# A change to a kernel

A Trainium2 kernel in raw Bass. Each change is traced through the code before it is run; then its result is given, and at the end why.

## The inputs

The reference program's inputs, by name, type and shape:

~~~text
x: float32 [4, 256, 256]
ctx_512: float32 [4, 256, 64]
L0_xattn_W0: float32 [8, 64, 32]
L0_xattn_a_self0: float32 [8, 32]
L0_xattn_a_neigh0: float32 [8, 32]
L0_xattn_b0: float32 [8, 32]
L0_xattn_W1: float32 [8, 256, 32]
L0_xattn_a_self1: float32 [8, 32]
L0_xattn_a_neigh1: float32 [8, 32]
L0_xattn_b1: float32 [8, 32]
L0_ffn_w_router: float32 [256, 8]
L0_ffn_w_gate: float32 [8, 256, 512]
L0_ffn_w_up: float32 [8, 256, 512]
L0_ffn_w_down: float32 [8, 512, 256]
L1_xattn_Wq: float32 [64, 64]
L1_xattn_Wk: float32 [64, 64]
L1_xattn_gamma_raw: float32 []
L1_ffn_ln1_w: float32 [256]
L1_ffn_ln2_w: float32 [256]
L1_ffn_Wq: float32 [256, 4096]
L1_ffn_Wk: float32 [256, 512]
L1_ffn_Wv: float32 [256, 512]
L1_ffn_Wo: float32 [4096, 256]
L1_ffn_Wr: float32 [256, 32]
L1_ffn_expert_bias: float32 [32]
L1_ffn_Wg: float32 [32, 256, 128]
L1_ffn_Wu: float32 [32, 256, 128]
L1_ffn_Wd: float32 [32, 128, 256]
L1_ffn_Wsg: float32 [256, 128]
L1_ffn_Wsu: float32 [256, 128]
L1_ffn_Wsd: float32 [128, 256]
~~~

## The kernel

This version passes the check below. Parts that the changes do not touch are left out, as marked.

~~~python
from contextlib import ExitStack
import numpy as np
import concourse.bass as bass
from concourse import mybir
P = 128
B, N, D = 4, 256, 256
T = B * N // P
NT = N // P
HC = D // P
FC = 64
GH, GO = 8, 32
E0, I0, K0 = 8, 512, 2
E1, I1, K1 = 32, 128, 8
TOPK = int(N * 0.3)
NH, KV, HD = 32, 4, 128
REP = NH // KV
EPS = 1e-5
# ... lines 18 to 23 left out
RING = 6
O_RING = 6
# ... lines 26 to 36 left out
X = mybir.AxisListType.X
def split_product(pe, out, lhs, rhs, first, last):
    pe.matmul(out, lhs[0], rhs[0], start=first, stop=False)
    pe.matmul(out, lhs[0], rhs[1], start=False, stop=False)
    return pe.matmul(out, lhs[1], rhs[0], start=False, stop=last)
def bcast(ap, where, count):
    return ap.unsqueeze(where).to_broadcast(
        list(ap.shape[:where]) + [count] + list(ap.shape[where:]))
class Chain:
    def __init__(self, eng, sem):
        self.eng, self.sem, self.n = eng, sem, 0
    def link(self, ins):
        self.n += 1
        ins.then_inc(self.sem, 1)
        self.eng.wait_ge(self.sem, self.n)
# ... lines 52 to 65 stand in the diff
          Wg, Wu, Wd, ident_in, ind_in, rope_q, rope_k, causal_in, before_in, out):
    with ExitStack() as ctx:
        def sb(name, shape, dt=F32):
            return ctx.enter_context(nc.sbuf_tensor(name, shape, dt))
        def sem(name):
            return ctx.enter_context(nc.semaphore(name))
        bank = [ctx.enter_context(nc.psum_tensor(f"bank{i}", [P, 512], F32)) for i in range(8)]
        xs = sb("xs", [P, T, D])
        actT = sb("actT", [P, HC, B * N])
        norm = sb("norm", [P, T, D])
        kv = sb("kv", [P, 2, B * N])
        ident = sb("ident", [P, P])
        stats = sb("stats", [P, T, 6])
        mv = sb("mv", [P, T, 2])
        sd = sb("sd", [P, T])
        rstd = sb("rstd", [P, T])
        mv3 = sb("mv3", [P, T, 2])
        sd3 = sb("sd3", [P, 2, T])
# ... lines 84 to 89 stand in the diff
        rk = sb("rk", [P, 2, N])
        causal = sb("causal", [P, 2 * P])
        wqk = sb("wqk", [FC, 2, FC])
        sim = sb("sim", [P, T, N])
        x3 = sim
# ... lines 95 to 97 left out
        route = sb("route", [P, 6, T, E1])
        rcol = sb("rcol", [P, 4, T])
        padded = sb("padded", [P, T, 16])
        kept = sb("kept", [P, T, 16])
        rtop = sb("rtop", [P, T, 8])
        wt1 = sb("wt1", [P, E1 + 1, T])
        wr0 = sb("wr0", [P, HC, E0])
        wr1 = sb("wr1", [P, HC, E1])
        eb = sb("eb", [P, E1])
# ... lines 107 to 115 left out
        early = ctx.enter_context(ExitStack())
        def sb_early(name, shape, dt=F32):
# ... lines 118 to 151 left out
        def sb_sparse(name, shape, dt=F32):
            return sparse.enter_context(nc.sbuf_tensor(name, shape, dt))
# ... lines 154 to 156 left out
        hid = sb_sparse("hid", [P, 2, I0])
        yg = sb_sparse("yg", [P, 3, D])
        sb_sparse("ahead", [P, 2 * HC * (REP + 1) * HD])
        before = sb_sparse("before", [P, P + TILES])
# ... lines 161 to 168 left out
        last = sb_sparse("last", [P, 2, T])
        slot = sb_sparse("slot", [P, K0, T], I32)
        w_tok = sb_sparse("w_tok", [P, K0, T])
# ... lines 172 to 191 stand in the diff
        gathered = ctx.enter_context(ExitStack())
        ytok = gathered.enter_context(nc.sbuf_tensor("ytok", [P, K0, T, D], F32))
        gathered.close()
        wo_r = sb("wo_r", [P, 2, 2, REP, D], F32R)
# ... lines 196 to 199 left out
        pmin = sb("pmin", [P, 4, 2])
        psum_ = sb("psum_", [P, 4, 2])
# ... lines 202 to 207 stand in the diff
        down_w = sb("down_w", [P, 2, I1 // P, D])
        x_rows = nc.dram_tensor("x_rows", (TILES * P, D), F32, kind="Internal").ap()
        y_rows = nc.dram_tensor("y_rows", (TILES * P, D), F32, kind="Internal").ap()
        S = {n: sem(n) for n in (
# ... lines 212 to 223 left out
            "adj_bias", "z_ready", "z_copied", "z_rest", "z_pool", "z_dve", "edge_done", "alpha_done", "alphaT_ready",
            "alphaT_act", "alphaT_dve", "av_done", "g_norm", "g_max", "g_exps", "g_elu",
# ... lines 226 to 232 stand in the diff
            "s_ready", "s_shift", "p_exp", "p_inv", "p_norm", "pT_ready", "pT_copied",
            "o_ready", "o_high", "o_copied", "o_used", "wo_added", "nought_set",
            "out_done")}
        expert_in = {1: (S["moe_in0"], S["moe_in1"])}
        mix = {
            1: dict(E=E1 + 1, IC=I1 // P, scale=1.0, wt=wt1, gu=S["gu1"], silu=S["silu1"],
                    hid=S["hid1"], down=S["down1"], acc=S["acc1"], whi=S["whi1"], wlo=S["wlo1"],
                    hidf=S["hidf1"], hidh=S["hidh1"], src=(Wg, Wu, Wd)),
# ... lines 241 to 261 left out
        Q_BANK, S_BANK, PT_BANK, O_BANK, W_BANK = bank[0:2], bank[2:4], bank[4], bank[5], bank[6:8]
        BLOCKS = 2 * KV
        BU = 2 * REP
        AU = BLOCKS * BU
        JOBS = REP + 2
# ... lines 267 to 272 stand in the diff
        def job_in(k, lag=0):
            n = next((n for n in range(BLOCKS * JOBS) if n // JOBS * BU + JOB_AT[n % JOBS] == k - lag), None)
            return None if n is None else (n, *divmod(n, JOBS))
# ... lines 276 to 388 left out
        def _(pe):
# ... lines 390 to 495 left out
            def turn_norm(which, w=None):
                for t in range(T + 2):
                    if t < T:
                        pe.wait_ge(S["norm_done"], which * T + t + 1)
                        if which * T + t >= 2:
                            pe.wait_ge(S["normT_copied"], which * T + t - 1)
                        for c in range(HC):
                            mm = pe.transpose(bank[t % 2][:, c * P:c * P + P], norm[:, t, c * P:c * P + P], ident[:])
                        mm.then_inc(S["normT_ready"], 1)
                    if w is not None and t >= 2:
                        E = w.shape[2]
                        pe.wait_ge(S["normT_copied"], which * T + t - 1)
                        for c in range(HC):
                            mm = pe.matmul(bank[2][:, (t - 2) * E:(t - 1) * E], actT[:, c, (t - 2) * P:(t - 1) * P],
# ... lines 510 to 554 stand in the diff
                pe.wait_ge(S["before_in"], 16)
                pe.wait_ge(S["chosen_done"], 1)
                pe.matmul(bank[3][:, 0:T * E0], before[:, 0:P], marks, start=True, stop=False)
# ... lines 558 to 562 left out
            def sparse_mixture():
                GB, UB, XB, HB, YB = bank[0:2], bank[2:4], bank[4], bank[5], bank[6:8]
# ... lines 565 to 596 left out
                def down(j):
                    pe.wait_ge(S["hgT_copied"], j + 1)
                    if j >= 2:
                        pe.wait_ge(S["y_copied"], j - 1)
                    for c in range(I0 // P):
                        mm = pe.matmul(YB[j % 2][:, 0:D], hgT[:, j % 2, c, :], flat_w[:, bass.ds(ats[j] + (2 * GU + c * D), D)],
                                       start=c == 0, stop=c == I0 // P - 1)
                    mm.then_inc(S["y_ready"], 1)
# ... lines 605 to 635 left out
            def attention():
# ... lines 637 to 689 left out
                def project_out(u):
                    blk, g, half, r, b2 = unit_of(u)
# ... lines 692 to 694 left out
                    if r == 0 and blk >= 1:
                        pe.wait_ge(S["wo_added"], 2 * (blk - 1) + b2 + 1)
                    if u < 2:
                        pe.wait_ge(S["normT_copied"], 2 * T)
# ... lines 699 to 707 left out
                for k in range(FIRST, END):
                    if 0 <= k - 2 < AU:
                        turn(k - 2)
                    if 0 <= k + 1 < AU:
# ... lines 712 to 717 stand in the diff
                        project_out(k - 5)
                    for t in {-1: (4, 5), 1: (6, 7)}.get(k, ()):
# ... lines 720 to 723 left out
            turn_norm(0, wr0)
            rank_slots()
            sparse_mixture()
            symmetric()
# ... lines 728 to 735 stand in the diff
            def roots(src, scale):
                act.activation(sd[:], src, ACT.Sqrt, bias=eps[:, 0:1], scale=scale).then_inc(S["sd_done"], 1)
            def graph_attention():
                FEAT, ZB, PTB = bank[0], bank[2:4], bank[4:6]
                def copy_z(k):
# ... lines 741 to 743 left out
                    act.activation(alpha[:, k % RING, :], ZB[k % 2][:], ACT.Copy, scale=NEG if k % 2 else 1.0).then_inc(S["z_copied"], 1)
                def copy_features(r):
                    act.wait_ge(S["feat_ready"], NT * (r + 1))
                    act.activation(feat[r % 2].rearrange("p u c -> p (u c)"), FEAT[:], ACT.Copy
                                   ).then_inc(S["feat_copied"], 1)
                def exps(k):
                    act.wait_ge(S["edge_done"], k + 1)
                    for nt in range(NT):
                        ins = act.activation(alpha[:, k % RING, nt * N:nt * N + N], alpha[:, k % RING, nt * N:nt * N + N],
                                             ACT.Exp, bias=edge_min[:, k % RING, nt:nt + 1], scale=-1.0)
                    ins.then_inc(S["alpha_done"], 1)
                def copy_T(k):
# ... lines 756 to 759 left out
                    act.activation(alphaT[:, j % 2, k % QUAD].rearrange("p m n -> p (m n)"), PTB[k % 2][:],
                                   ACT.Copy).then_inc(S["alphaT_act"], 1)
# ... lines 762 to 769 left out
                for k in range(LAST):
# ... lines 771 to 776 left out
                    if (j := quad_at(k, 1)) is not None:
# ... lines 778 to 810 stand in the diff
                    act.wait_ge(S["xg_turned"], j + 1)
                    if j >= 2:
                        act.wait_ge(S["up_ready"], j - 1)
                    act.activation(xgT[:, j % 2].rearrange("p c n -> p (c n)"), XB[:, j % 2 * D:j % 2 * D + D], ACT.Copy
                                   ).then_inc(S["xgT_copied"], 1)
                def gates(j):
                    act.wait_ge(S["gate_ready"], j + 1)
                    if j >= 2:
                        act.wait_ge(S["hid_done"], j - 1)
                    act.activation(gact[:, j % 2, :], GB[j % 2][:], ACT.Silu, scale=0.5).then_inc(S["gact_done"], 1)
                def copy_hidden(j):
# ... lines 822 to 824 left out
                    act.activation(hgT[:, j % 2].rearrange("p c n -> p (c n)"), HB[:], ACT.Copy).then_inc(S["hgT_copied"], 1)
                def copy_out(j):
# ... lines 827 to 829 left out
                    act.activation(yg[:, j % 3, :], YB[j % 2][:, 0:D], ACT.Copy).then_inc(S["y_copied"], 1)
                copy_rows(0)
                for j in range(TILES + 1):
                    if j < TILES:
                        gates(j)
                    if j >= 1:
                        copy_hidden(j - 1)
                    if j + 1 < TILES:
# ... lines 838 to 848 stand in the diff
                    ins = act.activation(actT[:, c, t * P:t * P + P], src[:, c * P:c * P + P],
                                         ACT.Copy, scale=lnw[:, which - 1, c:c + 1])
                ins.then_inc(S["normT_copied"], 1)
            def roots_in(b):
                sl = slice(NT * b, NT * b + NT)
                act.wait_ge(S["tok_var"], b + 1)
                act.activation(sd[:, sl], mv[:, sl, 1], ACT.Sqrt, bias=eps[:, 0:1]).then_inc(S["tok_sd"], 1)
            def roots_out(b):
                sl = slice(NT * b, NT * b + NT)
# ... lines 858 to 868 left out
            def attention():
# ... lines 870 to 903 left out
                for k in range(FIRST, END):
# ... lines 905 to 920 left out
                    if k == -3:
# ... lines 922 to 927 stand in the diff
            for j in range(2):
                for half in range(2):
                    act.wait_ge(S["qk_ready"], 2 * j + half + 1)
                    act.activation(qkT[:, j, 512 * half:512 * half + 512], bank[2 * j + half][0:FC, :], ACT.Copy
                                   ).then_inc(S["qk_copied"], 1)
            for t in range(T):
                act.wait_ge(S["sim_ready"], t + 1)
                act.activation(sim[:, t, :], bank[4 + t % 4][:, 0:N], ACT.Copy).then_inc(S["sim_copied"], 1)
                act.wait_ge(S["sim_copied"], t + 1)
                act.activation(sig[:, t, :], sim[:, t, :], ACT.Sigmoid, scale=1.0 / 16).then_inc(S["sig_done"], 1)
# ... lines 938 to 942 left out
            act.wait_ge(S["rmax_done"], 1)
            act.activation(route[:, 0, :, 0:E0], route[:, 0, :, 0:E0], ACT.Exp).then_inc(S["rexp_done"], 1)
# ... lines 945 to 949 left out
            for b in range(2):
                roots_out(b)
                for t in range(NT * b, NT * b + NT):
# ... lines 953 to 969 stand in the diff
                both = adj[:, b].rearrange("p u n -> p (u n)")
                pool.tensor_scalar(both, both, 1.0, MASK, ALU.add, ALU.mult).then_inc(S["adj_bias"], 1)
            bias(0)
            for k in range(ALL):
                if k % 2:
# ... lines 975 to 977 left out
                    pool.tensor_scalar(rest[:], alpha[:, k % RING, :], 1.0 / NEG - 1.0, 0.0, ALU.mult, ALU.min
                                       ).then_inc(S["z_rest"], 1)
                    pool.wait_ge(S["z_rest"], k // 2 + 1)
                    pool.tensor_tensor(alpha[:, k % RING, :], alpha[:, k % RING, :], rest[:], ALU.add
# ... lines 982 to 1003 stand in the diff
                for t in range(T):
                    pool.indirect_dma_start(
                        out=x_rows, out_offset=bass.IndirectOffsetOnAxis(ap=slot[:, k, t:t + 1], axis=0),
                        in_=norm[:, t, :], in_offset=None).then_inc(S["rows_out"], 16)
            def low_weights(g, p):
                n = len(WQK_PARTS) * g + p + 1
                src = wk_g[:] if p == 0 else wq_g[:, :, 2 * HD * (p - 1):2 * HD * p]
# ... lines 1011 to 1016 stand in the diff
                                   wo_r[:, g % 2, 0, 2 * p:2 * p + 2].bitcast(F32), ALU.subtract).then_inc(S["wo_lo"], 1)
            def sines(n, blk, i):
# ... lines 1019 to 1025 left out
                pool.tensor_tensor(rot_s[:, m % 2].rearrange("p (b n) -> p b n", b=2),
                                   swap[:, m % 2].rearrange("p (b n) -> p b n", b=2),
                                   bcast(tab[:, 1, :], 1, 2), ALU.mult).then_inc(S["q_sin"], 1)
            for p in range(len(WQK_PARTS)):
                low_weights(0, p)
            for par in range(3):
                pool.wait_ge(S[f"y_out{par}"], 16 * len(range(par, TILES, 3)))
            for t in range(T):
                for k in range(K0):
                    pool.indirect_dma_start(
                        out=ytok[:, k, t, :], out_offset=None, in_=y_rows,
                        in_offset=bass.IndirectOffsetOnAxis(ap=slot[:, k, t:t + 1], axis=0)).then_inc(S[f"tok_in{t}"], 16)
            pool.wait_ge(S["att_in"], 48)
            for k in range(FIRST, END):
                if (q := job_in(k, 1)) is not None:
                    sines(*q)
                if (part := wqk_part_in(k)) is not None:
# ... lines 1043 to 1049 stand in the diff
            def statistics(src):
                for t in range(T):
                    dve.bn_stats(stats[:, t, :], src[:, t, :])
                chain.link(dve.engine_nop())
                for t in range(T):
                    ins = dve.bn_aggr(mv[:, t, :], stats[:, t, :])
                ins.then_inc(S["rstd_done"], 1)
            def inverses(n):
                dve.wait_ge(S["sd_done"], n + 1)
                chain.link(dve.reciprocal(rstd[:], sd[:]))
# ... lines 1060 to 1158 left out
            def router0():
# ... lines 1160 to 1163 left out
                dve.tensor_tensor(R(0), logits, bcast(rcol[:, 0, :], 2, E0), ALU.subtract).then_inc(S["rmax_done"], 1)
# ... lines 1165 to 1196 left out
                chain.link(dve.tensor_tensor(ends[:], bcast(before[:, P:P + TILES], 2, E0), bcast(end, 1, TILES), ALU.is_ge))
                chain.link(dve.tensor_reduce(owner[:], ends[:], X, ALU.add))
                dve.tensor_scalar(w_at[:], owner[:], float(E0 - 1), float(WROW), ALU.min, ALU.mult).then_inc(S["owner_done"], 1)
                for k, test in enumerate((ALU.is_equal, ALU.not_equal)):
# ... lines 1201 to 1223 stand in the diff
                    chain.link(dve.tensor_copy(work[:], sim[:, t, :]))
                chain.link(dve.max(top8[:], work[:]))
                if r < rounds:
                    chain.link(dve.match_replace(work[:], top8[:], work[:], -3.0e38))
                else:
                    dve.scalar_tensor_tensor(sig[:, t, :], sim[:, t, :], top8[:, TOPK % 8 - 1:TOPK % 8], sig[:, t, :],
                                             ALU.is_ge, ALU.mult).then_inc(S["sig_kept"], 1)
            def sparse_mixture():
                UB = bank[2:4]
                steps = TOPK // 8 + 1
                each = -(-T * steps // TILES)
                for j in range(TILES):
# ... lines 1236 to 1239 left out
                    dve.tensor_tensor(hid[:, j % 2, :], gact[:, j % 2, :], UB[j % 2][:], ALU.mult).then_inc(S["hid_done"], 1)
                    for n in range(each * j, min(each * j + each, T * steps)):
                        keep_top(*divmod(n, steps))
            def split_activations(n, half):
                cols = slice(512 * half, 512 * half + 512)
                dve.wait_ge(S["normT_copied"], n * T + (half + 1) * (T // 2))
                dve.tensor_copy(actT_r[:, 0, :, cols], actT[:, :, cols]).then_inc(S["actT_hi"], 1)
# ... lines 1247 to 1295 stand in the diff
                        ins = layer_norm_tile(norm[:, t, :], t, src)
                    else:
                        ins = dve.tensor_scalar(norm[:, t, :], xs[:, t, :], rstd[:, t:t + 1], None, ALU.mult)
                    ins.then_inc(S["norm_done"], 1)
                    if which == 0 and t >= 1:
                        copy_norm(which, t - 1)
                if which == 0:
                    copy_norm(which, T - 1)
            def copy_norm(which, t):
                dve.wait_ge(S["normT_ready"], which * T + t + 1)
                dve.tensor_copy(actT[:, :, t * P:t * P + P], bank[t % 2][:, 0:D].rearrange("p (c n) -> p c n", c=HC)
                                ).then_inc(S["normT_copied"], 1)
# ... lines 1308 to 1319 left out
            def gather(b):
                sl, ts = tiles_of(b)
# ... lines 1322 to 1372 left out
            def attention():
# ... lines 1374 to 1442 left out
                for k in range(FIRST, END):
# ... lines 1444 to 1466 left out
                        normalise_rows(3)
                    if k == 3:
# ... lines 1469 to 1474 stand in the diff
            dve.wait_ge(S["x_in"], 16)
            statistics(xs)
            inverses(0)
# ... lines 1478 to 1483 left out
            dve.wait_ge(S["sig_done"], T)
            sparse_mixture()
# ... lines 1486 to 1500 stand in the diff
    a = {k: np.asarray(v) for k, v in inputs.items()}
    flat = lambda name: a[name].reshape(-1)
    heads_last = lambda w: np.transpose(w, (1, 0, 2)).reshape(w.shape[1], -1)
# ... lines 1504 to 1511 left out
    before = np.zeros((P, P + TILES), np.float32)
# ... lines 1513 to 1544 left out
~~~

## The check

Each version is built for the chip and then run in the instruction-level simulator with its race detector on. The run must end, and the outputs must be finite and agree with the reference within bounds. A version can fail by a data race, a semaphore race, a deadlock, NaN or inf, wrong values, a read of memory that it has not written, or a refusal by the build. The simulator fills memory that was never written with NaN and refuses most reads of bytes that still belong to an earlier tile.

## Change 1, to the kernel above

~~~diff
--- before.py
+++ after.py
@@ -52,14 +52,16 @@
     def restart(self):
         self.eng.sem_clear(self.sem)
         self.n = 0
+EARLY = ((0, 0), (1, 0), (2, 0), (0, 1), (1, 1), (2, 1), (3, 0), (3, 1))
+AHEAD = 3
 def expert_steps(eng, steps, body):
-    body(0, 0)
-    body(1, 1)
-    turns = (steps - 3) // 4
+    for s in range(AHEAD, len(EARLY)):
+        body(s, s % 4)
+    turns = (steps - len(EARLY) - 1) // 4
     with eng.Fori(0, turns) as i:
         for m in range(4):
-            body(i * 4 + (2 + m), (2 + m) % 4)
-    for s in range(2 + 4 * turns, steps):
+            body(i * 4 + (len(EARLY) + m), m)
+    for s in range(len(EARLY) + 4 * turns, steps):
         body(s, s % 4)
 def build(nc, x, ctxT, W0, W1, a_self0, a_neigh0, a_self1, a_neigh1, b01,
           w_router, w_gate, w_up, w_down, WqT, WkT, gamma, ln1, ln2, Wq, Wk, Wv, Wo, Wr, ebias,
@@ -84,6 +86,7 @@
         rstd3 = sb("rstd3", [P, 2, T])
         blend = sb("blend", [P, 2, T])
         eps = sb("eps", [P, 2])
+        minus_half = sb("minus_half", [P, NT])
         sq = sb("sq", [P, D])
         lnw = sb("lnw", [P, 2, HC])
         rq = sb("rq", [P, 2, N])
@@ -172,20 +175,24 @@
         sparse.close()
         actT_r = sb("actT_r", [P, 2, HC, B * N], F32R)
         parts = ctx.enter_context(ExitStack())
-        def sb_parts(name, shape):
-            return parts.enter_context(nc.sbuf_tensor(name, shape, F32R))
+        def sb_parts(name, shape, dt=F32R):
+            return parts.enter_context(nc.sbuf_tensor(name, shape, dt))
         gate_r = sb_parts("gate_r", [P, 2, 2, HC, I1])
         up_r = sb_parts("up_r", [P, 2, 2, HC, I1])
         down_r = sb_parts("down_r", [P, 2, 2, I1 // P, D])
         hidT = sb_parts("hidT", [P, 2, 2, I1 // P, 512])
+        gate_0 = sb_parts("gate_0", [P, 2, HC, I1])
+        up_0 = sb_parts("up_0", [P, 2, HC, I1])
+        down_0 = sb_parts("down_0", [P, 2, I1 // P, D])
+        silu = sb_parts("silu", [P, 2, 512], F32)
+        hidf = sb_parts("hidf", [P, 2, 512], F32)
         parts.close()
         wqk_r = sb("wqk_r", [P, 2, 2, HC, (REP + 1) * HD], F32R)
         swap = sb("swap", [P, 2, 512])
         resting = ctx.enter_context(ExitStack())
         def sb_resting(name, shape):
             return resting.enter_context(nc.sbuf_tensor(name, shape, F32))
-        silu = sb_resting("silu", [P, 2, 512])
-        hidf = sb_resting("hidf", [P, 2, 512])
+        sb_resting("below", [P, 2 * O_RING // 3, 512])
         norm_b = sb_resting("norm_b", [P, T // 2, D])
         resting.close()
         o_ring = sb("o_ring", [P, O_RING, 2, N], F32R)
@@ -202,6 +209,9 @@
         pinv = sb("pinv", [P, 4, 2])
         probT = sb("probT", [P, 2, 3 * P])
         nought = sb("nought", [P, 2 * D], BF16)
+        norm2 = sb("norm2", [P, T // 2, D])
+        ms = sb("ms", [P, T])
+        rms = sb("rms", [P, T])
         wo_g = sb("wo_g", [P, REP, D])
         gate_w = sb("gate_w", [P, 2, HC, I1])
         up_w = sb("up_w", [P, 2, HC, I1])
@@ -226,7 +236,7 @@
             "x1_ready", "x1_added",
             "rstd_done", "norm_done", "normT_ready", "normT_copied",
             "aT_ready", "aT_used", "tok_var", "tok_sd", "x3_var", "x3_sd",
-            "logit_ready", "rexp_done", "rmax_done",
+            "logit_ready", "rexp_done", "rmax_done", "sq_done", "ms_done", "rms_done", "norm2_done", "norm2T_ready",
             "gu1", "silu1", "hid1", "down1", "acc1", "whi1", "wlo1", "hidf1", "hidh1", "actT_hi", "actT_lo",
             "wqk_hi", "wqk_lo", "wo_hi", "wo_lo",
             "q_ready", "q_swapped", "q_taken", "q_sin", "q_rot",
@@ -267,6 +277,17 @@
         JOB_AT = (-7, -6, -4, -3, -1, 1, 2, 4, 5, 7)
         FIRST, END = JOB_AT[0], AU + 7
         WQK_PARTS = [slice(0, HD)] + [slice(HD + 2 * HD * p, 3 * HD + 2 * HD * p) for p in range(REP // 2)]
+        def placed(s, mod):
+            if isinstance(s, int) and s < len(EARLY):
+                e, half = EARLY[s]
+                if e in (0, 3):
+                    return half, (gate_0, up_0, down_0)
+                return half, tuple(w[:, e % 2] for w in (gate_r, up_r, down_r))
+            return mod % 2, tuple(w[:, mod // 2] for w in (gate_r, up_r, down_r))
+        def turn2_bank(t):
+            return (Q_BANK[0], Q_BANK[1], bank[1], bank[3])[t // 2][:, t % 2 * D:t % 2 * D + D]
+        def logit_bank(half):
+            return (Q_BANK[0] if half == 0 else bank[6])[:, 0:T // 2 * E1].rearrange("p (t e) -> p t e", t=T // 2)
         def unit_of(u):
             blk, rem = divmod(u, BU)
             return (blk, blk // 2, blk % 2) + divmod(rem, 2)
@@ -510,45 +531,79 @@
                                            w[:, c, :], start=c == 0, stop=c == HC - 1)
                 if w is not None:
                     mm.then_inc(S["logit_ready"], 1)
-            def mixture(which):
-                m = mix[which]
-                IC, steps = m["IC"], 2 * m["E"]
-                GB, UB, DB = bank[0:2], bank[2:4], bank[4:8]
-                def gate_up(s, mod):
-                    half, par = mod % 2, mod // 2
-                    if half == 0:
-                        pe.wait_ge(m["wlo"], 3 * (s // 2) + 3 if isinstance(s, int) else (s // 2) * 3 + 3)
-                    for ic in range(IC):
-                        q = s * IC + ic
-                        if not isinstance(s, int) or q >= 2:
-                            pe.wait_ge(m["hid"], q - 1)
-                        qp = (mod * IC + ic) % 2
-                        for dst, w in ((GB[qp], gate_r), (UB[qp], up_r)):
-                            for c in range(HC):
-                                mm = split_product(
-                                    pe, dst[:], [w[:, par, j, c, ic * P:ic * P + P] for j in range(2)],
-                                    [actT_r[:, j, c, half * 512:half * 512 + 512] for j in range(2)],
-                                    c == 0, c == HC - 1)
-                        mm.then_inc(m["gu"], 1)
-                def down(s, mod):
-                    pe.wait_ge(m["hid"], s * IC + IC)
-                    if not isinstance(s, int) or s >= 2:
-                        pe.wait_ge(m["acc"], s * 2 - 2)
-                    for j in range(4):
-                        for ic in range(IC):
-                            mm = split_product(
-                                pe, DB[2 * (mod % 2) + j // 2][:, j % 2 * D:j % 2 * D + D],
-                                [hidT[:, mod % 2, r, ic, j * P:j * P + P] for r in range(2)],
-                                [down_r[:, mod // 2, r, ic, :] for r in range(2)], ic == 0, ic == IC - 1)
-                        if j % 2 == 1:
-                            mm.then_inc(m["down"], 1)
+            GB, UB, DB = bank[0:2], bank[2:4], bank[4:8]
+            def gate_up(s, mod):
+                m = mix[1]
+                half, (gw, uw, dw) = placed(s, mod)
+                if isinstance(s, int) and s < 6:
+                    if s < AHEAD:
+                        pe.wait_ge(m["wlo"], 3 * s + 3)
+                    if s == 0:
+                        pe.wait_ge(S["actT_lo"], 3)
+                        pe.wait_ge(S["rexp_done"], 2)
+                    if s < 2:
+                        pe.wait_ge(S["s_shift"], AU - 1 + s)
+                    if s == AHEAD:
+                        pe.wait_ge(S["actT_lo"], 4)
+                elif half == 0:
+                    pe.wait_ge(m["wlo"], 3 * (s // 2) + 3 if isinstance(s, int) else (s // 2) * 3 + 3)
+                if not isinstance(s, int) or s >= 2:
+                    pe.wait_ge(m["hid"], s - 1)
+                for dst, w in ((GB[mod % 2], gw), (UB[mod % 2], uw)):
+                    for c in range(HC):
+                        mm = split_product(pe, dst[:], [w[:, j, c, :] for j in range(2)],
+                                           [actT_r[:, j, c, half * 512:half * 512 + 512] for j in range(2)],
+                                           c == 0, c == HC - 1)
+                mm.then_inc(m["gu"], 1)
+            def down(s, mod):
+                m = mix[1]
+                half, (gw, uw, dw) = placed(s, mod)
+                pe.wait_ge(m["hid"], s + 1)
+                if isinstance(s, int) and s == 1:
+                    pe.wait_ge(S["wo_added"], 2 * BLOCKS)
+                if isinstance(s, int) and s == 3:
+                    pe.wait_ge(S["rexp_done"], 3)
+                if not isinstance(s, int) or s >= 2:
+                    pe.wait_ge(m["acc"], s * 2 - 2)
+                for j in range(4):
+                    mm = split_product(
+                        pe, DB[2 * (mod % 2) + j // 2][:, j % 2 * D:j % 2 * D + D],
+                        [hidT[:, mod % 2, r, 0, j * P:j * P + P] for r in range(2)],
+                        [dw[:, r, 0, :] for r in range(2)], True, True)
+                    if j % 2 == 1:
+                        mm.then_inc(m["down"], 1)
+            def turn2(t):
+                pe.wait_ge(S["norm2_done"], t + 1)
+                if t < 4:
+                    pe.wait_ge(S["q_taken"], BLOCKS * JOBS - 1 + t // 2)
+                else:
+                    pe.wait_ge(mix[1]["hid"], 2)
+                for c in range(HC):
+                    mm = pe.transpose(turn2_bank(t)[:, c * P:c * P + P], norm2[:, t % 4, c * P:c * P + P], ident[:])
+                mm.then_inc(S["norm2T_ready"], 1)
+            def logits(half):
+                pe.wait_ge(S["normT_copied"], 2 * T + 4 * half + 4)
+                if half == 1:
+                    pe.wait_ge(mix[1]["acc"], 4)
+                for j in range(4):
+                    t = 4 * half + j
+                    for c in range(HC):
+                        mm = pe.matmul(logit_bank(half)[:, j, :], actT[:, c, t * P:t * P + P], wr1[:, c, :],
+                                       start=c == 0, stop=c == HC - 1)
+                mm.then_inc(S["logit_ready"], 1)
+            def mixture():
+                steps = 2 * mix[1]["E"]
                 def body(s, mod):
                     if not isinstance(s, int) or s + 1 < steps:
                         gate_up(s + 1, (mod + 1) % 4)
                     down(s, mod)
-                pe.wait_ge(S["rmax_done"], which + 1)
-                pe.wait_ge(S["actT_lo"], 4)
-                gate_up(0, 0)
+                down(0, 0)
+                down(1, 1)
+                for t in range(4, T):
+                    turn2(t)
+                gate_up(3, 3)
+                down(2, 2)
+                logits(1)
                 expert_steps(pe, steps, body)
             def rank_slots():
                 marks = chosen[:].rearrange("p t e -> p (t e)")
@@ -712,6 +767,14 @@
                         scores(k + 1)
                     if (q := job_in(k)) is not None:
                         project(*q)
+                    if k in (AU - 7, AU - 6):
+                        turn2(2 * (k - AU + 7))
+                        turn2(2 * (k - AU + 7) + 1)
+                    if k == AU - 4:
+                        logits(0)
+                    if k in (AU - 1, AU + 1, AU + 3):
+                        s = (k - AU + 1) // 2
+                        gate_up(s, s)
                     if 0 <= k - 3 < AU:
                         weigh(k - 3)
                     if 0 <= k - 5 < AU:
@@ -728,8 +791,7 @@
             for t in range(4):
                 turn_rows_norm(t)
             attention()
-            turn_norm(2, wr1)
-            mixture(1)
+            mixture()
         @block.scalar
         def _(act):
             chain = Chain(act, S["act_chain"])
@@ -778,33 +840,54 @@
                         exp_out(j)
                     if (r := starts_in(k, 1)) is not None:
                         copy_features(r)
-            def high_parts(which, e, par):
-                m = mix[which]
-                IC = m["IC"]
-                act.wait_ge(expert_in[which][par], e * 24 + (48 - 24 * par))
-                if not isinstance(e, int) or e >= 2:
+            def high_parts(e, par):
+                m = mix[1]
+                act.wait_ge(expert_in[1][par], e * 24 + (48 - 24 * par))
+                if isinstance(e, int) and e == 0:
+                    act.wait_ge(S["q_ready"], BLOCKS * JOBS)
+                if not isinstance(e, int) or e >= 3:
                     act.wait_ge(m["down"], e * 4 - 4)
-                I = IC * P
-                for w, r in ((gate_w[:, par, :, 0:I], gate_r[:, par, 0, :, 0:I]),
-                             (up_w[:, par, :, 0:I], up_r[:, par, 0, :, 0:I]),
-                             (down_w[:, par, 0:IC, :], down_r[:, par, 0, 0:IC, :])):
+                first = isinstance(e, int) and e in (0, 3)
+                for w, r in ((gate_w[:, par], gate_0[:, 0] if first else gate_r[:, par, 0]),
+                             (up_w[:, par], up_0[:, 0] if first else up_r[:, par, 0]),
+                             (down_w[:, par], down_0[:, 0] if first else down_r[:, par, 0])):
                     act.activation(r, w, ACT.Copy).then_inc(m["whi"], 1)
-            def mixture(which):
-                m = mix[which]
-                IC = m["IC"]
-                last = 2 * m["E"] - 2
+            def gates(s, mod):
+                m = mix[1]
+                act.wait_ge(m["gu"], s + 1)
+                if not isinstance(s, int) or s >= 2:
+                    act.wait_ge(m["hid"], s - 1)
+                act.activation(silu[:, mod % 2, :], bank[mod % 2][:], ACT.Silu, scale=m["scale"]).then_inc(m["silu"], 1)
+            def mixture():
+                last = 2 * mix[1]["E"] - 2
                 def body(s, mod):
-                    for ic in range(IC):
-                        q = s * IC + ic
-                        qp = (mod * IC + ic) % 2
-                        act.wait_ge(m["gu"], q + 1)
-                        if not isinstance(s, int) or q >= 2:
-                            act.wait_ge(m["hid"], q - 1)
-                        act.activation(silu[:, qp, :], bank[qp][:], ACT.Silu, scale=m["scale"]
-                                       ).then_inc(m["silu"], 1)
+                    gates(s, mod)
+                    if isinstance(s, int) and s == AHEAD:
+                        exps_of_logits(1)
                     if mod % 2 == 0 and (not isinstance(s, int) or s < last):
-                        high_parts(which, s // 2 + 1, (mod // 2 + 1) % 2)
-                expert_steps(act, 2 * m["E"], body)
+                        high_parts(s // 2 + 1, (mod // 2 + 1) % 2)
+                expert_steps(act, 2 * mix[1]["E"], body)
+            def squares(t):
+                act.wait_ge(S["wo_added"], 2 * (BLOCKS - 2) + t // 2 + 1)
+                if t >= 1:
+                    act.wait_ge(S["sq_done"], t)
+                act.activation(sq[:], xs[:, t, :], ACT.Square, scale=1.0 / 16, accum_out=ms[:, t:t + 1]
+                               ).then_inc(S["sq_done"], 1)
+            def scaled_rows(t):
+                act.wait_ge(S["rms_done"], t // 2 + 1)
+                if t >= 4:
+                    act.wait_ge(S["norm2T_ready"], t - 3)
+                act.activation(norm2[:, t % 4, :], xs[:, t, :], ACT.Copy, scale=rms[:, t:t + 1]).then_inc(S["norm2_done"], 1)
+            def copy_rows2(t):
+                act.wait_ge(S["norm2T_ready"], t + 1)
+                for c in range(HC):
+                    ins = act.activation(actT[:, c, t * P:t * P + P], turn2_bank(t)[:, c * P:c * P + P],
+                                         ACT.Copy, scale=lnw[:, 1, c:c + 1])
+                ins.then_inc(S["normT_copied"], 1)
+            def exps_of_logits(half):
+                act.wait_ge(S["logit_ready"], 2 + half)
+                act.activation(route[:, 0, 4 * half:4 * half + 4, :], logit_bank(half), ACT.Exp, scale=-1.0
+                               ).then_inc(S["rexp_done"], 1)
             def sparse_mixture():
                 GB, XB, HB, YB = bank[0:2], bank[4], bank[5], bank[6:8]
                 def copy_rows(j):
@@ -838,11 +921,6 @@
                         copy_rows(j + 1)
                     if j >= 1:
                         copy_out(j - 1)
-            def squares():
-                for t in range(T):
-                    act.wait_ge(S["wo_added"], 2 * (BLOCKS - 2) + t // 2 + 1)
-                    chain.link(act.activation(sq[:], xs[:, t, :], ACT.Square, accum_out=mv[:, t, 0:1]))
-                roots(mv[:, :, 0], 1.0 / D)
             def scaled_copy(which, t, src):
                 act.wait_ge(S["normT_ready"], which * T + t + 1)
                 for c in range(HC):
@@ -922,6 +1000,19 @@
                         roots_out(3)
                     for t in {0: (4, 5), 2: (6, 7)}.get(k, ()):
                         scaled_copy(1, t, turn_bank(t))
+                    if k in (AU, AU + 2, AU + 4):
+                        gates((k - AU) // 2, (k - AU) // 2)
+                    for t in {AU - 11: (0, 1), AU - 10: (2, 3), AU + 4: (4, 5), AU + 5: (6, 7)}.get(k, ()):
+                        squares(t)
+                    for t in {AU - 9: (0, 1), AU - 8: (2, 3), AU + 5: (4, 5), AU + 6: (6, 7)}.get(k, ()):
+                        scaled_rows(t)
+                    for t in {AU - 6: (0, 1), AU - 5: (2, 3), AU + 6: (4, 5, 6, 7)}.get(k, ()):
+                        copy_rows2(t)
+                    if k in (AU - 7, AU - 4, AU - 2):
+                        e = (AU - 7, AU - 4, AU - 2).index(k)
+                        high_parts(e, e % 2)
+                    if k == AU - 3:
+                        exps_of_logits(0)
             act.wait_ge(S["sim_in"], 64)
             act.wait_ge(S["zero_done"], 1)
             act.activation(gam[:, 1:2], gam[:, 0:1], ACT.Sigmoid).then_inc(S["gam_done"], 1)
@@ -953,17 +1044,11 @@
                     scaled_copy(1, t, turn_bank(t))
             roots_in(2)
             attention()
-            squares()
-            high_parts(1, 0, 0)
-            for t in range(T):
-                scaled_copy(2, t, bank[t % 2])
-            act.wait_ge(S["logit_ready"], 2)
-            act.activation(route[:, 0, :, :], bank[2][:, 0:T * E1].rearrange("p (t e) -> p t e", t=T),
-                           ACT.Sigmoid).then_inc(S["rexp_done"], 1)
-            mixture(1)
+            mixture()
         @block.gpsimd
         def _(pool):
             chain = Chain(pool, S["pool_chain"])
+            pool.memset(minus_half[:], -0.5)
             pool.memset(sq[:], 0.0).then_inc(S["row_zeroed"], 1)
             def bias(b):
                 pool.wait_ge(S["adj_ready"], b + 1)
@@ -982,22 +1067,24 @@
                                        ).then_inc(S["z_pool"], 1)
                 if (r := starts_in(k, 4)) is not None and r < B:
                     bias(r)
-            def low_parts(which):
-                m = mix[which]
-                I = m["IC"] * P
-                def expert(e, par):
-                    for j, (w, r) in enumerate(((gate_w[:, par, :, 0:I], gate_r[:, par, :, :, 0:I]),
-                                                (up_w[:, par, :, 0:I], up_r[:, par, :, :, 0:I]),
-                                                (down_w[:, par, 0:m["IC"], :], down_r[:, par, :, 0:m["IC"], :]))):
-                        pool.wait_ge(m["whi"], e * 3 + (j + 1))
-                        ins = pool.tensor_tensor(r[:, 1], w, r[:, 0].bitcast(F32), ALU.subtract)
-                        ins.then_inc(m["wlo"], 1)
-                pairs = m["E"] // 2
+            def low_parts(e, par=None):
+                m = mix[1]
+                first = isinstance(e, int) and e in (0, 3)
+                par = e % 2 if isinstance(e, int) else par
+                for j, (w, r) in enumerate(((gate_w[:, par], gate_0[:] if first else gate_r[:, par]),
+                                            (up_w[:, par], up_0[:] if first else up_r[:, par]),
+                                            (down_w[:, par], down_0[:] if first else down_r[:, par]))):
+                    pool.wait_ge(m["whi"], e * 3 + (j + 1))
+                    pool.tensor_tensor(r[:, 1], w, r[:, 0].bitcast(F32), ALU.subtract).then_inc(m["wlo"], 1)
+            def later_low_parts():
+                m = mix[1]
+                low_parts(3)
+                pairs = (m["E"] - 4) // 2
                 with pool.Fori(0, pairs) as i:
                     for par in range(2):
-                        expert(i * 2 + par, par)
-                for e in range(2 * pairs, m["E"]):
-                    expert(e, e % 2)
+                        low_parts(i * 2 + (4 + par), par)
+                for e in range(4 + 2 * pairs, m["E"]):
+                    low_parts(e)
             pool.wait_ge(S["zero_out"], 16 * TILES)
             pool.wait_ge(S["slot_done"], 1)
             for k in range(K0):
@@ -1011,6 +1098,12 @@
                 pool.wait_ge(S["wqk_hi"], n)
                 pool.tensor_tensor(wqk_r[:, g % 2, 1, :, WQK_PARTS[p]], src,
                                    wqk_r[:, g % 2, 0, :, WQK_PARTS[p]].bitcast(F32), ALU.subtract).then_inc(S["wqk_lo"], 1)
+            def inverse_rms(p):
+                sl = slice(2 * p, 2 * p + 2)
+                pool.wait_ge(S["sq_done"], 2 * p + 2)
+                pool.tensor_scalar(ms[:, sl], ms[:, sl], EPS, None, ALU.add).then_inc(S["ms_done"], 1)
+                pool.wait_ge(S["ms_done"], p + 1)
+                pool.tensor_tensor(rms[:, sl], ms[:, sl], minus_half[:], ALU.pow).then_inc(S["rms_done"], 1)
             def low_outputs(g, p):
                 pool.wait_ge(S["wo_hi"], REP // 2 * g + p + 1)
                 pool.tensor_tensor(wo_r[:, g % 2, 1, 2 * p:2 * p + 2], wo_g[:, 2 * p:2 * p + 2],
@@ -1043,7 +1136,11 @@
                     low_weights(*part)
                 if (part := wo_part_in(k)) is not None:
                     low_outputs(*part)
-            low_parts(1)
+                if k in (AU - 10, AU - 9, AU + 5, AU + 6):
+                    inverse_rms((AU - 10, AU - 9, AU + 5, AU + 6).index(k))
+                if k in (AU - 7, AU - 4, AU - 2):
+                    low_parts((AU - 7, AU - 4, AU - 2).index(k))
+            later_low_parts()
         @block.vector
         def _(dve):
             chain = Chain(dve, S["dve_chain"])
@@ -1201,23 +1298,31 @@
                     chain.link(dve.tensor_tensor(pick[:], rank, bcast(last[:, 0, :], 2, E0), test))
                     chain.link(dve.tensor_tensor(pick[:], pick[:], weight, ALU.mult))
                     chain.link(dve.tensor_reduce(w_tok[:, k, :], pick[:], X, ALU.add))
-            def router1():
-                dve.wait_ge(S["rexp_done"], 2)
-                chain.link(dve.tensor_tensor(route[:, 1], route[:, 0], bcast(eb[:], 1, T), ALU.add))
-                for t in range(T):
-                    dve.max(rtop[:, t, :], route[:, 1, t, :])
-                chain.link(dve.engine_nop())
-                for t in range(T):
-                    dve.match_replace(route[:, 2, t, :], rtop[:, t, :], route[:, 1, t, :], -3.0e38)
-                chain.link(dve.engine_nop())
-                chain.link(dve.tensor_tensor(route[:, 3], route[:, 2], route[:, 1], ALU.not_equal))
-                chain.link(dve.tensor_tensor(route[:, 4], route[:, 3], route[:, 0], ALU.mult))
-                chain.link(dve.tensor_reduce(rcol[:, 0, :], route[:, 4], X, ALU.add))
-                chain.link(dve.reciprocal(rcol[:, 1, :], rcol[:, 0, :]))
-                dve.memset(wt1[:, E1, :], 1.0)
-                chain.link(dve.tensor_tensor(wt1[:, 0:E1, :].rearrange("p e t -> p t e"), route[:, 4],
-                                             bcast(rcol[:, 1, :], 2, E1), ALU.mult))
-                chain.link(dve.engine_nop())
+            def router1(half, part):
+                ts = slice(4 * half, 4 * half + 4)
+                R = lambda j: route[:, j, ts, :]
+                if part == 0:
+                    dve.wait_ge(S["rexp_done"], 2 + half)
+                    chain.link(dve.tensor_scalar(R(0), R(0), 1.0, None, ALU.add))
+                    chain.link(dve.reciprocal(R(0), R(0)))
+                    chain.link(dve.tensor_tensor(R(1), R(0), bcast(eb[:], 1, T // 2), ALU.add))
+                    for t in range(4 * half, 4 * half + 4):
+                        ins = dve.max(rtop[:, t, :], route[:, 1, t, :])
+                    chain.link(ins)
+                    return
+                for t in range(4 * half, 4 * half + 4):
+                    ins = dve.match_replace(route[:, 2, t, :], rtop[:, t, :], route[:, 1, t, :], -3.0e38)
+                chain.link(ins)
+                chain.link(dve.tensor_tensor(R(3), R(2), R(1), ALU.not_equal))
+                chain.link(dve.tensor_tensor(R(4), R(3), R(0), ALU.mult))
+                chain.link(dve.tensor_reduce(rcol[:, 0, ts], R(4), X, ALU.add))
+                chain.link(dve.reciprocal(rcol[:, 1, ts], rcol[:, 0, ts]))
+                dve.memset(wt1[:, E1, ts], 1.0)
+                chain.link(dve.tensor_tensor(wt1[:, 0:E1, ts].rearrange("p e t -> p t e"), R(4),
+                                             bcast(rcol[:, 1, ts], 2, E1), ALU.mult))
+            def add_x3(t):
+                dve.wait_ge(S["norm2_done"], t + 1)
+                chain.link(dve.tensor_tensor(xs[:, t, :], xs[:, t, :], x3[:, t, :], ALU.add))
             def keep_top(t, r):
                 rounds = TOPK // 8
                 if r == 0:
@@ -1247,49 +1352,57 @@
                 dve.wait_ge(S["actT_hi"], 2 * (n - 1) + half + 1)
                 dve.tensor_tensor(actT_r[:, 1, :, cols], actT[:, :, cols], actT_r[:, 0, :, cols].bitcast(F32),
                                   ALU.subtract).then_inc(S["actT_lo"], 1)
-            def mixture(which):
-                m = mix[which]
-                IC, wt = m["IC"], m["wt"]
-                DB = bank[4:8]
-                def multiply(s, mod):
-                    if not isinstance(s, int) or s >= 2:
-                        dve.wait_ge(m["down"], s * 2 - 2)
-                    for ic in range(IC):
-                        qp = (mod * IC + ic) % 2
-                        dve.wait_ge(m["silu"], s * IC + (ic + 1))
-                        dve.tensor_tensor(hidf[:, qp, :], silu[:, qp, :], bank[2 + qp][:], ALU.mult
-                                          ).then_inc(m["hidf"], 1)
-                        dve.wait_ge(m["hidf"], s * IC + (ic + 1))
-                        dve.tensor_copy(hidT[:, mod % 2, 0, ic, :], hidf[:, qp, :]).then_inc(m["hidh"], 1)
-                        dve.wait_ge(m["hidh"], s * IC + (ic + 1))
-                        dve.tensor_tensor(hidT[:, mod % 2, 1, ic, :], hidf[:, qp, :],
-                                          hidT[:, mod % 2, 0, ic, :].bitcast(F32), ALU.subtract
-                                          ).then_inc(m["hid"], 1)
-                def add(s, mod):
-                    e = s // 2 if isinstance(s, int) else None
-                    for j in range(4):
-                        t = 4 * (mod % 2) + j
-                        if j % 2 == 0:
-                            dve.wait_ge(m["down"], s * 2 + (j // 2 + 1))
-                        if j == 0 and (e is None or s >= 2):
-                            dve.wait_ge(m["acc"], s * 2 - 2)
-                        if e is not None:
-                            w = wt[:, e, t:t + 1]
-                        else:
-                            w = wt[:, bass.ds((s - (mod % 2)) // 2, 1), t:t + 1].rearrange("p e t -> p (e t)")
-                        ins = dve.scalar_tensor_tensor(xs[:, t, :], DB[2 * (mod % 2) + j // 2][:, j % 2 * D:j % 2 * D + D],
-                                                       w, xs[:, t, :], ALU.mult, ALU.add)
-                        if j % 2 == 1:
-                            ins.then_inc(m["acc"], 1)
-                steps = 2 * m["E"]
-                multiply(0, 0)
-                if which == 1:
-                    chain.link(dve.tensor_tensor(xs[:], xs[:], x3[:], ALU.add))
+            DB = bank[4:8]
+            def multiply(s, mod):
+                m = mix[1]
+                qp = mod % 2
+                if not isinstance(s, int) or s >= 2:
+                    dve.wait_ge(m["down"], s * 2 - 2)
+                dve.wait_ge(m["silu"], s + 1)
+                dve.tensor_tensor(hidf[:, qp, :], silu[:, qp, :], bank[2 + qp][:], ALU.mult).then_inc(m["hidf"], 1)
+                dve.wait_ge(m["hidf"], s + 1)
+                dve.tensor_copy(hidT[:, qp, 0, 0, :], hidf[:, qp, :]).then_inc(m["hidh"], 1)
+                dve.wait_ge(m["hidh"], s + 1)
+                dve.tensor_tensor(hidT[:, qp, 1, 0, :], hidf[:, qp, :], hidT[:, qp, 0, 0, :].bitcast(F32), ALU.subtract
+                                  ).then_inc(m["hid"], 1)
+            def add(s, mod):
+                m, wt = mix[1], wt1
+                half = placed(s, mod)[0]
+                early = isinstance(s, int) and s < len(EARLY)
+                for j in range(4):
+                    t = 4 * half + j
+                    if j % 2 == 0:
+                        dve.wait_ge(m["down"], s * 2 + (j // 2 + 1))
+                    if j == 0 and not (isinstance(s, int) and s == 0):
+                        dve.wait_ge(m["acc"], 2 * s if early else s * 2 - 2)
+                    if isinstance(s, int):
+                        e = EARLY[s][0] if early else s // 2
+                        w = wt[:, e, t:t + 1]
+                    else:
+                        w = wt[:, bass.ds((s - (mod % 2)) // 2, 1), t:t + 1].rearrange("p e t -> p (e t)")
+                    ins = dve.scalar_tensor_tensor(xs[:, t, :], DB[2 * (mod % 2) + j // 2][:, j % 2 * D:j % 2 * D + D],
+                                                   w, xs[:, t, :], ALU.mult, ALU.add)
+                    if j % 2 == 1:
+                        ins.then_inc(m["acc"], 1)
+            def mixture():
+                steps = 2 * mix[1]["E"]
                 def body(s, mod):
                     if not isinstance(s, int) or s + 1 < steps:
                         multiply(s + 1, (mod + 1) % 4)
                     add(s, mod)
-                expert_steps(dve, steps, body)
+                multiply(2, 2)
+                split_activations(2, 1)
+                add(0, 0)
+                add(1, 1)
+                multiply(3, 3)
+                add(2, 2)
+                for t in range(4, T):
+                    add_x3(t)
+                multiply(4, 0)
+                router1(1, 0)
+                router1(1, 1)
+                add(3, 3)
+                expert_steps(dve, steps, lambda s, mod: None if isinstance(s, int) and s == AHEAD else body(s, mod))
             def normalised(which, subtract, src=xs):
                 for t in range(T):
                     if subtract:
@@ -1469,6 +1582,14 @@
                         split_activations(1, 1)
                     if 0 <= k - 6 < T:
                         residual(k - 6)
+                    if 0 <= k - (AU - 7) < 4:
+                        add_x3(k - (AU - 7))
+                    if k == AU - 4:
+                        split_activations(2, 0)
+                    if k in (AU - 2, AU - 1):
+                        router1(0, k - (AU - 2))
+                    if k in (AU + 1, AU + 3):
+                        multiply((k - AU - 1) // 2, (k - AU - 1) // 2)
             dve.memset(eps[:, 1:2], EPS * EPS)
             dve.memset(eps[:, 0:1], EPS).then_inc(S["zero_done"], 1)
             prepare_vectors()
@@ -1486,15 +1607,7 @@
             learned()
             into_attention()
             attention()
-            inverses(2)
-            dve.wait_ge(S["wo_added"], 2 * BLOCKS)
-            normalised(2, False)
-            split_activations(2, 0)
-            split_activations(2, 1)
-            dve.wait_ge(S["rexp_done"], 2)
-            dve.engine_nop().then_inc(S["rmax_done"], 1)
-            router1()
-            mixture(1)
+            mixture()
 def kernel(**inputs):
     import concourse.bacc as bacc
     from concourse.bass_utils import run_bass_kernel_spmd
~~~

### Trace

1. Hunks in order.
- `expert_steps` starts at `AHEAD`=3; `EARLY` reorders steps 0..7.
- New `minus_half` [P,2]; `gate_0`, `up_0`, `down_0`, `silu`, `hidf` join `parts`; `below` pads `resting`; new `norm2`, `ms`, `rms`; five new semaphores.
- `placed`, `turn2_bank` (banks 0,1,1,3), `logit_bank` (banks 0,6).
- PE: `gate_up`, `down`, `turn2`, `logits`; early calls inside attention; `turn_norm(2, wr1)` removed.
- ACT: `high_parts`, `gates`, `squares`, `scaled_rows`, `copy_rows2`, `exps_of_logits`; Sigmoid becomes Exp.
- Pool: memset of `minus_half`, `low_parts`, `inverse_rms` with `ALU.pow`.
- DVE: `router1` by halves, `add_x3`, `multiply`, `add`, reordered `mixture`; `inverses(2)`, `normalised(2)` and the `rmax_done` increment removed.

2. Constants: T=8, BLOCKS=8, REP=8, BU=16, AU=128, JOBS=10, steps=66, END=AU+7. `turns`=(66-8-1)//4=14, so the loop covers s=8..63 with mod m=s%4, and the tail is 64, 65. Steps 3..7 run statically. Every step is covered once.

3. Weight slots. `EARLY` maps s to (e,half): 0→(0,0), 1→(1,0), 2→(2,0), 3→(0,1), 4→(1,1), 5→(2,1), 6→(3,0), 7→(3,1). e0 and e3 use `gate_0`; e1 uses slot 1; e2 uses slot 0. Does a refill overtake a reader? `high_parts(e)` waits `down >= 4e-4`, and each step adds 2 to `down`.
- e3 (ACT at s=4) waits 8 = down(0..3); the last e0 use is s=3.
- e4 (s=6, slot 0) waits 12 = down(0..5); the last e2 use is s=5.
- e5 (s=8, slot 1) waits 16; e1 ended at s=4.
- e32 at s=62 waits 124, freeing e30 at s=60, 61.
PE `gate_up(6)` waits `wlo >= 12`, which needs `low_parts(3)`, which needs `whi` 10..12 from e3. The counts stay in order e=0,1,2,3,4.

4. Can e3 deadlock? ACT at s=4 needs down(3). PE's body(3) does gate_up(4), then down(3), which waits `hid >= 4` and `rexp_done >= 3`. ACT issues `exps_of_logits(1)` at s=3, earlier in its stream. It waits `logit_ready >= 3`, which PE gives in `logits(1)` after `acc >= 4` and `normT_copied >= 24`. DVE does add(0), add(1) after down(0), down(1); the copies come from ACT at AU+6. The chain resolves.

5. Second-half norm. ACT at AU+4: gates(2), squares 4,5 (`wo_added >= 15`). At AU+5: squares 6,7 (`>= 16`), scaled_rows 4,5 (`rms_done >= 3`, Pool's `inverse_rms(2)` waits `sq_done >= 6`). At AU+6: scaled_rows 6,7, then copy_rows2 4..7, which wait for PE `turn2(4..7)`. PE first does down(0) and down(1), needing `hid` 1, 2 (DVE at AU+1, AU+3) and `wo_added >= 16`. The last project_out is at k=AU+4. `scaled_rows` waits `norm2T_ready >= t-3` before it rewrites `norm2[:, t%4]`; those turns ran at AU-7 and AU-6. No cycle appears.

6. Banks after attention. turn2(4,5) writes bank 1, last read by gates(1); turn2(6,7) writes bank 3, last read by multiply(1). Both are closed by `pe.wait_ge(mix[1]["hid"], 2)`. Next, `gate_up(3, 3)` writes GB[1]=bank 1 and UB[1]=bank 3 over the transposes. Are the copies finished? At s==AHEAD it waits `actT_lo >= 4`. `split_activations(2, 1)` waits `normT_copied >= 16+8=24`, all of copy_rows2. That line closes it.

7. Bank conflicts inside one bank. turn2(4) and turn2(5) write the two halves of bank 1. copy_rows2(4) on ACT waits only `norm2T_ready >= 5`. Could it read bank 1 while PE still writes turn2(5) there? At AU+6 ACT does scaled_rows 6,7 and then copy_rows2(4). PE's turn2(5) waits `norm2_done >= 6` and follows turn2(4). No wait of ACT covers turn2(5): `scaled_rows(7)` waits only `norm2T_ready >= 4`. The same holds for copy_rows2(6) against turn2(7) in bank 3, and the wait of copy_rows2 alone covers neither turn2(1) before copy_rows2(0) in bank 0 nor turn2(3) before copy_rows2(2) in bank 1. The Trainium skill, PSUM — Partial Sum Buffer, states that a TensorE write and a ScalarE read in one bank and quadrant collide even at disjoint columns. The removed code alternated `bank[t % 2]` per tile with a `normT_copied` wait, so it had no such pair. Whether an unprinted wait in ACT's step orders this is not visible (lines 905 to 920 left out). At AU-6 an earlier ACT wait on `s_ready` or `pT_ready` from PE step AU-6 or later could cover turn2(1), issued at AU-7. At AU+6 PE has left attention, so no attention semaphore can cover turn2(5) or turn2(7). This pair is unordered at bank level, though the bytes are disjoint.

8. Test against existing printed code. `copy_rows` reads `XB[:, j % 2 * D:...]`, half of bank 4, after `xg_turned >= j+1`; its PE side is left out, so it decides nothing. The old `down`/`add` pair increments once per full bank (`j % 2 == 1`), which shows whole-bank guarding as the kernel's rule. `turn2` increments per half bank. The suspicion of step 7 stands.

9. Bank 0 in attention. `logits(0)` at AU-4 waits `normT_copied >= 20`, so the copies out of banks 0 and 1 are done. This count assumes the which=1 copies reached 16 at k=2. `gate_up(0)` waits `rexp_done >= 2`, after the Exp read of bank 0. gate_up(1) writes bank 1 after that PE wait. UB banks 2, 3 are S_BANK: `s_shift >= AU-1+s` gives 127 for bank 2 (u=126) and 128 for bank 3. Whether later readers of S_BANK exist is in left-out lines.

10. DB banks. down(0) writes banks 4, 5 (PT, O) after the final project_out in PE order; waits for their copies sit in left-out lines. down(1) writes 6, 7 after `wo_added >= 16`. `logits(1)` writes bank 6 after `acc >= 4`; down(3) waits `rexp_done >= 3`. These are closed.

11. `xs`. add_x3(t) waits `norm2_done >= t+1`, after the last ACT read. add(0..2) touch tiles 0..3 only; add_x3(4..7) precede add(3) and are chained. Early adds wait `acc >= 2s`, covering repeated halves. `router1(1, ·)` writes `wt1` before add(3). Values: Square with scale 1/16 sums x²/256 = mean; plus EPS, power -0.5; 1/(1+exp(-x)) is the sigmoid. These agree.

12. Aliasing and legality. The grown `parts` overlaps `wqk_r`, `swap` and beyond. `gate_0` starts 48 KiB in, after 8+8+8+16 = 40 KiB... recount: gate_r 2·2·2·128·4 = 4 KiB, up_r 4, down_r 4, hidT 8, so `gate_0` starts at 20 KiB and `parts` ends at 34 KiB. `wqk_r` is 2·2·2·1152·4 = 36 KiB, so all of it lies under `wqk_r`, and `q_ready >= 80` in high_parts(0) closes the overwrite. Net growth is about 4 KiB; the total cannot be formed. The Trainium skill does not say whether `ALU.pow` runs on GpSimd. `minus_half` is read much later, behind many Pool waits.

13. Weighing. Counts, slots and values close, and no deadlock appears. The open fault is step 7: ACT reads one half of bank 1 or 3 while PE may write the other half, with no wait between them. It is structural on every schedule if the detector checks by bank, and harmless if it checks by bytes. A build refusal of `pow` on Pool is possible but unshown. The forecast is a PSUM bank conflict, with a pass the next most likely result.

Verdict before the run: it fails with a data race (chance of passing: 40 in 100).

### Result

The version failed with a data race.

~~~text
PsumBankConflict: PSUM bank conflict (core 0): Activation READ(bank1) and the earlier PE WRITE(bank1) both use PSUM bank 1, partitions 0-31, and nothing orders them: the earlier instruction is PE instruction #3426 and engine Activation is only synchronized with PE instructions through #3424.
Prior Instruction I-6745 :  PE Matmult out=[dt.float32@bank1_set+384:[[512, 128], [1, 128]]] in=[dt.float32@ident_set:[[128, 128], [1, 128]], dt.float32@norm2_set+384:[[1024, 128], [1, 128]]] start_tensor_calc=True stop_tensor_calc=True is_transpose=True tile_size=(128, 128) tile_position=(0, 0)  update:S[norm2T_ready]++1
Current Instruction I-9615 : ACT Activation wait:S[norm2T_ready]>=5 out=[dt.float32@actT_set+512:[[2048, 128], [1, 128]]] in=[dt.float32@bank1_set:[[512, 128], [1, 128]], 0, dt.float32@lnw_set+2:[[4, 128], [1, 1]], 0] func=ActivationFunctionType.Copy 
~~~

## Trying a fix

Step 7 found it. Activation's wait:S[norm2T_ready]>=5 reads bank1 for copy_rows2(4), synchronized only through PE #3424, while PE #3426 is turn2(5)'s last transpose at bank1_set+384. Waiting on the pair's count, `t // 2 * 2 + 2`, also mends tile 6, and it raises the count for tiles 0 and 2.

~~~diff
--- before.py
+++ after.py
@@ -880,5 +880,5 @@
                 act.activation(norm2[:, t % 4, :], xs[:, t, :], ACT.Copy, scale=rms[:, t:t + 1]).then_inc(S["norm2_done"], 1)
             def copy_rows2(t):
-                act.wait_ge(S["norm2T_ready"], t + 1)
+                act.wait_ge(S["norm2T_ready"], t // 2 * 2 + 2)
                 for c in range(HC):
                     ins = act.activation(actT[:, c, t * P:t * P + P], turn2_bank(t)[:, c * P:c * P + P],
~~~

The counts become 2, 4, 6 and 8, so both tiles of a bank are turned before ACT reads either. No cycle appears: scaled_rows(6) and scaled_rows(7) precede copy_rows2(4), and turn2(5) needs only norm2_done at 6. At AU-6 both source rows were issued at AU-9. The later waits on acc, rexp_done and actT_lo count out for banks 1, 3 and 6. The remaining risk is a later fault in the reordered mixture that this stop hid. Chance of passing: 86 in 100.

The patched version passed the check.

The run confirms the repair; the patched version was not run on a chip. The patch cures the fault. It gives up only the copy of an even tile beside the odd tile's transposes in that bank, which is the conflict itself.

The forecast's "turn2(5) needs only norm2_done at 6" is false: `turn2(5)` also waits for `hid` 2, behind `down(0)` and `down(1)`. That adds no cycle. The need at tiles 0 and 2 rests on left-out lines.

## Why change 1 failed

The rule comes from the Trainium skill, PSUM — Partial Sum Buffer: two engines on one bank and quadrant collide even at disjoint columns, so the guard goes by bank and quadrant, not by columns; these transposes and copies cover all four quadrants. Before the change, `turn_norm` put each tile in `bank[t % 2]` and waited on `normT_copied` before reusing it.

A chip would be harmed when the accesses overlap: that page reports `PSUM_COLLISION` and mostly wrong data for the colliding read.

The trace in hindsight. Step 7 decided it. The result settles step 13's doubt, since the conflict was reported for disjoint columns of one bank. Step 13's "harmless if it checks by bytes" is true of the check only, not of a chip. The build accepted `ALU.pow` on Pool; its values on a chip are not run.

Step 12's first figures, "48 KiB" and "40 KiB", are false; its recount (20, 34, 36 KiB) is right, and it makes "overlaps `wqk_r`, `swap` and beyond" false too, since `parts` ends under `wqk_r`. Its "Net growth is about 4 KiB" follows from the diff: `norm2` adds 4 KiB, and `below` takes the 8 KiB that `silu` and `hidf` had.

The total that step 12 could not form, the open points of steps 8, 9 and 10 and the early pairs of step 7 rest on left-out lines. The pass of the patched version shows no second fault.

To carry over. When a change packs two PE outputs into one PSUM bank, check every PE write into that bank that shares a quadrant with a read by another engine, not just the write of the columns read: either the reader's wait covers the write, or PE waits for the read before it writes.
